# Two mixture-of-experts feed-forward layers around a gated scan-and-convolution token mixer

A Trainium2 kernel in raw Bass, and a series of changes to it. Each change is traced through the code, then its result is given.

The kernel normalizes 2048 tokens in four chunks of 512, keeps each row as a high and a low float16 half, and multiplies in three passes to recover precision. Each feed-forward layer runs a shared expert, routes tokens to 64 experts, and walks 32 expert pairs: GpSimd gathers 128 token rows, TensorE transposes and multiplies them, ScalarE and VectorE apply the activation and the gate, and GpSimd scatter-adds the result into two DRAM planes. Between the two layers stands a mixing block with a running sum, a three-tap convolution and gates. Weights, gathered rows and results rotate through small rings (`W`, `W1`, `XG`, `XD`, `HT2`, `YO`), and PSUM through pairs of banks (`psT`, `psA`, `psC`). Explicit semaphores order everything: a `full` count for each use of a bank, a `free` count for its release, and counters such as `h_ready` and `w_split` between engines.

## The inputs

The reference program's inputs, by name, type and shape:

~~~text
L0_attn_x: float32 [8, 256, 256]
L0_attn_Wu: float32 [256, 256]
L0_attn_bu: float32 [256]
L0_attn_Wv: float32 [256, 256]
L0_attn_bv: float32 [256]
L0_attn_Wg1: float32 [64, 256]
L0_attn_bg1: float32 [64]
L0_attn_Wg2: float32 [256, 64]
L0_attn_bg2: float32 [256]
L0_attn_conv_w: float32 [256, 1, 3]
L0_attn_conv_b: float32 [256]
L0_ffn_gate_w: float32 [64, 256]
L0_ffn_e_bias: float32 [64]
L0_ffn_w1: float32 [64, 128, 256]
L0_ffn_w2: float32 [64, 256, 128]
L0_ffn_shared_up_w: float32 [512, 256]
L0_ffn_shared_down_w: float32 [256, 512]
~~~

## The kernel

This version passes the check below. Parts that the changes do not touch are left out, as marked.

~~~python
from contextlib import ExitStack
import concourse.bass as bass
from concourse import mybir
ALU = mybir.AluOpType
ACT = mybir.ActivationFunctionType
AX = mybir.AxisListType
F32 = mybir.dt.float32
BF16 = mybir.dt.bfloat16
F16 = mybir.dt.float16
U32 = mybir.dt.uint32
P = 128
EPS = 1e-5
TOPK = 6
NGRP = 8
TOPG = 4
CAP = 64
ROUTE_SCALE = 2.5
HALF = 0.5
FAR = 1e30
PASSES = ((0, 0), (1, 0), (0, 1))
def build(nc, x, wexp, ebias, wsplit, sdown, wu, wg2, convb, vecs, consts, keys, out):
    T, D = x.shape
    NT = T // P
    KD = D // P
    E = wexp.shape[1]
    I = P
    SH = sdown.shape[1] * P
    HB = SH // P
    GS = E // NGRP
    NP = E // 2
    assert 2 * CAP == P
    CH = 512
    NC = T // CH
    TC = CH // P
    L = 256
    SEQ = CH // L
    DH = wg2.shape[0]
    HT = T // 2
    CHAINS = 2
    WR = 7
    SR = 4
    XR = 8
    SW = L + 2
    XGW = D + E
    NLN = 3
    with ExitStack() as ctx:
        def sb(name, shape, dt=F32):
            return ctx.enter_context(nc.sbuf_tensor(name, shape, dt))
        def sem(name):
            return ctx.enter_context(nc.semaphore(name))
        X = sb("X", [P, NT, D])
        XF = sb("XF", [P, TC, D])
        XN = sb("XN", [P, NT, 2, D], F16)
        XT = sb("XT", [P, 2, KD, T // L * SW + 2], F16)
        S = sb("S", [P, 2, 2 * D])
        HID = sb("HID", [P, 2, HB, CH])
        W = sb("W", [P, WR, 2, KD * I + D])
        W1 = sb("W1", [P, SR, 2, 2, KD * I], F16)
        XG = sb("XG", [P, XR, XGW])
        XD = sb("XD", [P, 3, 2 * KD * P], F16)
        RH = sb("RH", [P, 3, P])
        HT2 = sb("HT2", [P, 3, P])
        YO = sb("YO", [P, 4, D])
        GC = sb("GC", [P, 4])
        GJ = sb("GJ", [P, 4, 2])
        SCR = sb("SCR", [P, 10112])
        raw = HID[:, :, :, :].rearrange("p a b c -> p (a b c)")[:, 0:wsplit.shape[1] + 3 * KD * P]
        w16 = sb("w16", [P, 2, raw.shape[1]], F16)
        sd = sb("sd", [P, HB, D])
        eb = sb("eb", [P, E])
        wus = sb("wus", [P, KD, D])
        cbs = sb("cbs", [1, D])
        cb16 = sb("cb16", [1, 2, D], F16)
        one16 = sb("one16", [1, P], F16)
        wg2s = sb("wg2s", [DH, D])
        vec = sb("vec", [P, vecs.shape[1]])
        cst = sb("cst", [P, consts.shape[1]])
        st = sb("st", [P, NT, 6])
# ... lines 79 to 82 left out
        identb = sb("identb", [P, P], BF16)
        ident16 = sb("ident16", [P, P], F16)
        keyrow = sb("keyrow", [P, HT])
        gidx = sb("gidx", [P, NP], U32)
# ... lines 87 to 89 left out
        def cut(n):
            nonlocal o
            o += n
            return cst[:, o - n:o]
# ... lines 94 to 104 left out
        def half_of(n):
            nonlocal o
            o += KD * n
            return w16[:, :, o - KD * n:o].rearrange("p h (k n) -> p h k n", k=KD)
        gw, su, wu16, wv16, wg16 = half_of(E), half_of(SH), half_of(D), half_of(D), half_of(DH)
        assert o == wsplit.shape[1]
        diag = w16[:, :, o:].rearrange("p h (j k n) -> p h j k n", j=3, k=KD)
        def tokens(half, k, t, n, shift=0):
            b = t // L * SW + 2 + t % L + shift
            if n <= L:
                return XT[:, half, k, b:b + n]
            return XT[:, half, k, b:b + n // L * SW].rearrange("p (s l) -> p s l", l=SW)[:, :, 0:L]
        at = 0
        def take(n):
            nonlocal at
            at += n
            return SCR[:, at - n:at]
        sco = take(NT * E).rearrange("p (t e) -> p t e", e=E)
        scb = take(NT * E).rearrange("p (t e) -> p t e", e=E)
        msk = take(NT * (E + 2)).rearrange("p (t e) -> p t e", e=E + 2)
        rep = take(NT * (E + 2)).rearrange("p (t e) -> p t e", e=E + 2)
        tA = take(NT * E)
        tB = take(NT * E)
        tC = take(NT * E)
        keyA = take(HT)
        keyB = take(HT)
        top = take(NT * 8).rearrange("p (t k) -> p t k", k=8)
        gsc = take(NT * NGRP).rearrange("p (t g) -> p t g", g=NGRP)
        gpen = take(NT * NGRP).rearrange("p (t g) -> p t g", g=NGRP)
        wsum = take(NT)
        wrec = take(NT)
        lst = take(P)
        lstA = take(P)
        lstB = take(P)
        assert at <= 10112
        PL = SCR[:, 0:2 * TC * CHAINS * 2 * D].rearrange("p (b t c d) -> p b t c d", b=2, t=TC, d=D)
        at = 0
        hA = take(CH)
        gT = take(KD * CH).rearrange("p (k t) -> p k t", k=KD)
        ug = take(KD * CH).rearrange("p (k t) -> p k t", k=KD)
        vg = take(KD * CH).rearrange("p (k t) -> p k t", k=KD)
        cum = take(KD * CH).rearrange("p (k t) -> p k t", k=KD)
        go = take(2 * KD * CH).rearrange("p (b k t) -> p b k t", b=2, k=KD)
        psT = [ctx.enter_context(nc.psum_tensor(f"psT{b}", [P, 512], F32)) for b in range(2)]
        psA = [ctx.enter_context(nc.psum_tensor(f"psA{b}", [P, 512], F32)) for b in range(2)]
        psC = [ctx.enter_context(nc.psum_tensor(f"psC{b}", [P, 512], F32)) for b in range(2)]
        psR = [ctx.enter_context(nc.psum_tensor(f"psR{b}", [P, 512], F32)) for b in range(2)]
        YR = 2 * T + 2 * P
        table = nc.dram_tensor("table", [T, XGW], F32)
        planes = [nc.dram_tensor(f"plane{c}", [YR, D], F32) for c in range(CHAINS)]
        x_loaded = [sem(f"x_loaded{g}") for g in range(NC)]
        const_loaded = sem("const_loaded")
        raw_loaded = sem("raw_loaded")
        late_loaded = sem("late_loaded")
        diag_made = sem("diag_made")
# ... lines 160 to 163 left out
        shared_added = sem("shared_added")
        w_hi = sem("w_hi")
        w_split = sem("w_split")
        w_loaded = [sem(f"w_loaded{b}") for b in range(WR)]
        T_full = [sem(f"T_full{b}") for b in range(2)]
        T_free = [sem(f"T_free{b}") for b in range(2)]
        A_full = [sem(f"A_full{b}") for b in range(2)]
        A_free = [sem(f"A_free{b}") for b in range(2)]
        C_full = [sem(f"C_full{b}") for b in range(2)]
        C_free = [sem(f"C_free{b}") for b in range(2)]
        dve_step = sem("dve_step")
# ... lines 175 to 211 left out
        NPAIR = NT // 2
        T_ln = [0, NPAIR + NP, 2 * NPAIR + NP]
        T_ex = [NPAIR, 3 * NPAIR + NP]
        UP = NC * HB
        NA = 3 + 2 * KD * 2 - 2 + 0
        ATT_A = 1 + 3 * KD
        A_up = [0, UP + NP + NC * ATT_A]
        A_ex = [UP, 2 * UP + NP + NC * ATT_A]
        A_att = UP + NP
        C_dn = [0, NPAIR + NP + NPAIR]
        C_ex = [NPAIR, 3 * NPAIR + NP]
        C_att = NPAIR + NP
        def full(sems, n):
            return sems[n % 2], n // 2 + 1
        def scatters(f, i, c):
            return f * len(range(c, NP, CHAINS)) + len(range(c, i, CHAINS))
# ... lines 228 to 233 left out
        def _(sp):
            sp.dma_start(X[:, 0:TC, :], x_t[:, 0:TC, :]).then_inc(x_loaded[0], 16)
            sp.dma_start(cst[:, :], consts).then_inc(const_loaded, 16)
            sp.dma_start(vec[:, :], vecs).then_inc(const_loaded, 16)
            sp.dma_start(X[:, TC:2 * TC, :], x_t[:, TC:2 * TC, :]).then_inc(x_loaded[1], 16)
            sp.dma_start(raw[:, 0:wsplit.shape[1]], wsplit).then_inc(raw_loaded, 16)
            sp.dma_start(cbs[:, :], convb).then_inc(raw_loaded, 16)
            for g in range(2, NC):
                sp.dma_start(X[:, g * TC:(g + 1) * TC, :], x_t[:, g * TC:(g + 1) * TC, :]).then_inc(x_loaded[g], 16)
            for dst, src in ((eb[:, :], ebias), (sd[:, :, :], sdown), (keyrow[:, :], keys), (wus[:, :, :], wu),
                             (wg2s[:, :], wg2)):
                sp.dma_start(dst, src).then_inc(late_loaded, 16)
            def clear_planes(f):
                if f == 0:
                    sp.wait_ge(const_made, 1)
                for c in range(CHAINS):
                    for b in range(2 * (f > 0)):
                        sp.wait_ge(plane_loaded[b], 16 * CHAINS * (NC // 2))
                    dst = planes[c][:, :].rearrange("(p r) d -> p r d", p=P)
                    sp.dma_start(dst, zero[:, None, :].to_broadcast([P, YR // P, D])).then_inc(planes_zero[c], 16)
            def load_weights(f, i):
                n = f * NP + i
                if n >= WR:
                    b, a = divmod(n - WR, NP)
                    sp.wait_ge(*full(C_full, C_ex[b] + a))
                    sp.wait_ge(w_split, n - WR + 1)
                sp.dma_start(W[:, n % WR, :, :], wexp[:, 2 * i:2 * i + 2, :]).then_inc(w_loaded[n % WR], 16)
            for f in range(2):
                for g in range(NC):
                    sp.wait_ge(xn_ready, (2 * f * NC) + g + 1)
                    sp.dma_start(table_t[:, g * TC:(g + 1) * TC, 0:D],
                                 XN[:, g * TC:(g + 1) * TC, :, :].rearrange("p t h d -> p t (h d)").bitcast(F32)
                                 ).then_inc(xn_stored, 16)
                for q in range(WR):
                    load_weights(f, q)
                if f == 0:
                    clear_planes(0)
                sp.wait_ge(gates_ready, f + 1)
                sp.dma_start(table_t[:, :, D:XGW], tB.rearrange("p (t e) -> p t e", e=E)).then_inc(gates_stored, 16)
                sp.wait_ge(list_split, f + 1)
                sp.dma_start(lst[0:CAP, CAP:P], lst[CAP:P, 0:CAP]).then_inc(list_joined, 16)
                for q in range(WR, NP):
                    load_weights(f, q)
                for g in range(NC):
                    n = f * NC + g
                    b = n % 2
                    for c in range(CHAINS):
                        sp.wait_ge(scattered[c], 16 * scatters(f, NP, c))
                    if g >= 2:
                        sp.wait_ge(plane_used, n - 1)
                    elif f == 0:
                        pass
                    for c in range(CHAINS):
                        sp.dma_start(PL[:, b, :, 2 * c:2 * c + 2, :],
                                     plane_t[c][:, g * TC:(g + 1) * TC, :].rearrange("p t (c d) -> p t c d", c=2)
                                     ).then_inc(plane_loaded[b], 16)
                if f == 0:
                    clear_planes(1)
            for g in range(NC):
                sp.wait_ge(x_final, g + 1)
                sp.dma_start(out_t[:, g * TC:(g + 1) * TC, :], X[:, g * TC:(g + 1) * TC, :]).then_inc(out_stored, 16)
            sp.wait_ge(out_stored, 16 * NC)
        @block.gpsimd
        def _(pool):
# ... lines 298 to 302 left out
            def roots(ln, g):
                pool.wait_ge(mean_var, ln * NC + g + 1)
                pool.tensor_tensor(rstd[:, g * TC:(g + 1) * TC], mv[:, g * TC:(g + 1) * TC, 1], mh[:, :],
                                   ALU.pow).then_inc(rstd_ready, 1)
            def low_half(ln, g):
                pool.wait_ge(xhi_ready, ln * NC + g + 1)
                pool.tensor_tensor(XN[:, g * TC:(g + 1) * TC, 1, :], XF[:, :, :], XN[:, g * TC:(g + 1) * TC, 0, :],
                                   ALU.subtract).then_inc(xn_ready, 1)
# ... lines 311 to 319 left out
            for f in range(2):
# ... lines 321 to 328 left out
                def gather(i):
                    n = f * NP + i
                    if n >= XR:
                        pool.wait_ge(*full(T_full, T_ex[f] + i - XR if i >= XR else T_ex[0] + NP - XR + i))
                        pool.wait_ge(gc_ready, n - XR + 1)
                    pool.indirect_dma_start(XG[:, n % XR, :], None, table[:, :],
                                            bass.IndirectOffsetOnAxis(ap=gidx[:, i:i + 1], axis=0),
                                            bounds_check=T - 1, oob_is_err=False).then_inc(gathered[n % XR], 16)
# ... lines 337 to 340 left out
                for i in range(NP):
# ... lines 342 to 347 left out
                    pool.indirect_dma_start(planes[c][:, :], bass.IndirectOffsetOnAxis(ap=sidx[:, i:i + 1], axis=0),
                                            YO[:, n % 4, :], None, bounds_check=YR - 1, oob_is_err=True,
                                            compute_op=ALU.add).then_inc(scattered[c], 16)
                    if i + XR < NP:
# ... lines 352 to 358 left out
        def _(pe):
            def products(out, lhsT, rhs, ks, first=True, last=True):
                todo = [(a, b, k) for a, b in PASSES for k in range(ks)]
                for i, (a, b, k) in enumerate(todo):
                    mm = pe.matmul(out, lhsT(a, k), rhs(b, k), start=first and i == 0, stop=last and i == len(todo) - 1)
                return mm
            def layernorm_T(ln, g):
                pe.wait_ge(xn_ready, ln * NC + g + 1)
                for q in range(g * TC // 2, (g + 1) * TC // 2):
                    n = T_ln[ln] + q
                    if n >= 2:
                        pe.wait_ge(T_free[n % 2], n // 2)
                    pt = psT[n % 2][:, :].bitcast(F16)
                    for h in range(2):
                        for k in range(KD):
# ... lines 374 to 377 left out
            def logits(f, g):
                for q in range(g * TC // 2, (g + 1) * TC // 2):
                    pe.wait_ge(xt_ready, 2 * f * NPAIR + q + 1)
                    for j in (2 * q, 2 * q + 1):
                        mm = products(psR[j // 8][:, j % 8 * E:(j % 8 + 1) * E], lambda h, k: tokens(h, k, j * P, P),
                                      lambda h, k: gw[:, h, k, :], KD)
                    mm.then_inc(logits_ready, 1)
            def up(f, c):
                for h in range(HB):
                    n = A_up[f] + c * HB + h
                    if n >= 2:
                        pe.wait_ge(A_free[n % 2], n // 2)
                    products(psA[n % 2][:, :], lambda a, k: su[:, a, k, h * P:(h + 1) * P],
                             lambda b, k: tokens(b, k, c * CH, CH), KD).then_inc(A_full[n % 2], 1)
            def down(f, c):
                pe.wait_ge(hid_ready, f * UP + (c + 1) * HB)
                for q in range(TC // 2):
                    n = C_dn[f] + c * TC // 2 + q
                    if n >= 2:
                        pe.wait_ge(C_free[n % 2], n // 2)
                    for j in range(2):
                        tt = (2 * q + j) * P
                        for h in range(HB):
                            mm = pe.matmul(psC[n % 2][:, j * D:(j + 1) * D], HID[:, c % 2, h, tt:tt + P], sd[:, h, :],
                                           start=(h == 0), stop=(h == HB - 1))
                    mm.then_inc(C_full[n % 2], 1)
            def mask_T(f):
                pe.wait_ge(mask_ready, f + 1)
                pb = psR[0][:, :].bitcast(BF16)
                for t in range(NT // 2):
                    mm = pe.transpose(pb[:, t * P:(t + 1) * P], maskb[:, t, :, :].rearrange("p h e -> p (h e)"), identb[:, :])
                mm.then_inc(maskT_ready, 1)
            def key_slots(f):
                pe.wait_ge(slots_ready, f + 1)
                for h in range(2):
                    mm = pe.matmul(psR[1][h * CAP:(h + 1) * CAP, 0:NP], lstB[0:E, 0:CAP], sel[0:E, h * NP:(h + 1) * NP],
                                   start=True, stop=True)
                mm.then_inc(keyslot_ready, 1)
            def turn(f, i):
                n = f * NP + i
                pe.wait_ge(gathered[n % XR], 16 * (n // XR + 1))
                u = T_ex[f] + i
                pe.wait_ge(T_free[u % 2], u // 2)
                pt, rows = psT[u % 2][:, :].bitcast(F16), XG[:, n % XR, 0:D].bitcast(F16)
                for b in range(2 * KD):
                    mm = pe.transpose(pt[:, b * P:(b + 1) * P], rows[:, b * P:(b + 1) * P], ident16[:, :])
                mm.then_inc(T_full[u % 2], 1)
            def first(f, i):
                n = f * NP + i
                pe.wait_ge(w_split, n + 1)
                pe.wait_ge(xd_ready, n + 1)
                u = A_ex[f] + i
                pe.wait_ge(A_free[u % 2], u // 2)
                for s in range(2):
                    mm = products(psA[u % 2][:, s * CAP:(s + 1) * CAP],
                                  lambda a, k: W1[:, n % SR, a, s, k * I:(k + 1) * I],
                                  lambda b, k: XD[:, n % 3, (b * KD + k) * P + s * CAP:(b * KD + k) * P + (s + 1) * CAP], KD)
                mm.then_inc(A_full[u % 2], 1)
            def second(f, i):
                n = f * NP + i
                pe.wait_ge(h_ready, n + 1)
                u = C_ex[f] + i
                pe.wait_ge(C_free[u % 2], u // 2)
                for s in range(2):
                    mm = pe.matmul(psC[u % 2][s * CAP:(s + 1) * CAP, 0:D], HT2[:, n % 3, s * CAP:(s + 1) * CAP],
                                   W[:, n % WR, s, KD * I:], start=True, stop=True)
                mm.then_inc(C_full[u % 2], 1)
            def ffn(f):
                up(f, 0)
                up(f, 1)
                mask_T(f)
                down(f, 0)
                up(f, 2)
                down(f, 1)
                up(f, 3)
                down(f, 2)
                down(f, 3)
                key_slots(f)
                for s in range(NP + 3):
                    if s < NP:
                        turn(f, s)
                    if 1 <= s <= NP:
                        first(f, s - 1)
                    if s >= 3:
                        second(f, s - 3)
            def attention(c):
                n = [A_att + c * ATT_A]
                def slot():
                    u = n[0]
                    n[0] += 1
                    pe.wait_ge(A_free[u % 2], u // 2)
                    return u
                pe.wait_ge(xt_ready, NPAIR + (c + 1) * TC // 2)
                u = slot()
                products(psA[u % 2][0:DH, :], lambda a, k: wg16[:, a, k, :], lambda b, k: tokens(b, k, c * CH, CH),
                         KD).then_inc(A_full[u % 2], 1)
                pe.wait_ge(hA_ready, c + 1)
                for r in range(KD):
                    u = slot()
                    pe.matmul(psA[u % 2][:, :], wg2s[:, r * P:(r + 1) * P], hA[0:DH, :],
                              start=True, stop=True).then_inc(A_full[u % 2], 1)
                for w in (wu16, wv16):
                    for r in range(KD):
                        u = slot()
                        products(psA[u % 2][:, :], lambda a, k: w[:, a, k, r * P:(r + 1) * P],
                                 lambda b, k: tokens(b, k, c * CH, CH), KD).then_inc(A_full[u % 2], 1)
            def att_project(c):
                pe.wait_ge(go_ready, c + 1)
                for q in range(TC // 2):
                    u = C_att + c * TC // 2 + q
                    pe.wait_ge(C_free[u % 2], u // 2)
                    for j in range(2):
# ... lines 490 to 493 left out
                        for k in range(KD):
                            for tap in range(3):
                                products(psC[u % 2][:, j * D + k * P:j * D + (k + 1) * P],
                                         lambda a, _: tokens(a, k, c * CH + tt, P, tap - 1),
                                         lambda b, _: diag[:, b, tap, k, :], 1, False, False)
                        for r in range(KD):
                            mm = pe.matmul(psC[u % 2][:, j * D:(j + 1) * D], go[:, c % 2, r, tt:tt + P],
                                           wus[:, r, :], start=False, stop=(r == KD - 1))
                    mm.then_inc(C_full[u % 2], 1)
            pe.wait_ge(dve_step, 2)
            for g in range(NC):
# ... lines 505 to 522 left out
        def _(act):
            steps = [0]
            def link(ins):
                steps[0] += 1
                ins.then_inc(act_step, 1)
                act.wait_ge(act_step, steps[0])
            def high_half(ln, g):
                act.wait_ge(xf_ready, ln * NC + g + 1)
                act.activation(XN[:, g * TC:(g + 1) * TC, 0, :], XF[:, :, :], ACT.Copy).then_inc(xhi_ready, 1)
            def xt_copy(ln, g):
                for q in range(g * TC // 2, (g + 1) * TC // 2):
                    n = T_ln[ln] + q
                    act.wait_ge(*full(T_full, n))
                    act.copy(XT[:, :, :, q * SW + 2:(q + 1) * SW].rearrange("p h k l -> p (h k) l").bitcast(F32),
                             psT[n % 2][:, :].rearrange("p (a t) -> p a t", a=2 * KD)).then_inc(xt_ready, 1)
                    act.wait_ge(xt_ready, ln * NPAIR + q + 1)
                    act.nop().then_inc(T_free[n % 2], 1)
            def hidden(f, c):
                for h in range(HB):
                    n = A_up[f] + c * HB + h
                    act.wait_ge(*full(A_full, n))
                    if h == 0 and f * NC + c >= 2:
                        pass
                    link(act.activation(HID[:, c % 2, h, :], psA[n % 2][:, :], ACT.Relu))
                    act.nop().then_inc(A_free[n % 2], 1)
                    act.activation(HID[:, c % 2, h, :], HID[:, c % 2, h, :], ACT.Square).then_inc(hid_ready, 1)
            def shared_out(f, c):
                for q in range(TC // 2):
                    n = C_dn[f] + c * TC // 2 + q
                    act.wait_ge(*full(C_full, n))
                    z = f * NPAIR + c * TC // 2 + q
                    if z >= 2:
                        act.wait_ge(shared_added, z - 1)
                    act.activation(S[:, z % 2, :], psC[n % 2][:, :], ACT.Copy, scale=HALF).then_inc(shared_ready, 1)
                    act.wait_ge(shared_ready, z + 1)
                    act.nop().then_inc(C_free[n % 2], 1)
            def ffn(f):
                act.wait_ge(logits_ready, (f + 1) * NPAIR)
                for h in range(2):
                    ins = act.activation(sco[:, h * 8:(h + 1) * 8, :],
                                         psR[h][:, :].rearrange("p (t e) -> p t e", e=E), ACT.Sigmoid)
                    ins.then_inc(scores_ready, 1)
                hidden(f, 0)
                hidden(f, 1)
                shared_out(f, 0)
                hidden(f, 2)
                shared_out(f, 1)
                hidden(f, 3)
                shared_out(f, 2)
                shared_out(f, 3)
                def relu(i):
                    n = f * NP + i
                    u = A_ex[f] + i
                    act.wait_ge(*full(A_full, u))
                    if n >= 3:
                        act.wait_ge(h_ready, n - 2)
                    act.activation(RH[:, n % 3, :], psA[u % 2][:, 0:P], ACT.Relu).then_inc(relu_ready, 1)
                    act.wait_ge(relu_ready, n + 1)
                    act.nop().then_inc(A_free[u % 2], 1)
                def gated(i):
                    n = f * NP + i
                    u = C_ex[f] + i
                    act.wait_ge(*full(C_full, u))
                    act.wait_ge(gc_ready, n + 1)
                    if n >= 4:
                        b, a = divmod(n - 4, NP)
                        act.wait_ge(scattered[a % CHAINS], 16 * (scatters(b, a, a % CHAINS) + 1))
                    act.activation(YO[:, n % 4, :], psC[u % 2][:, 0:D], ACT.Copy, scale=GC[:, n % 4:n % 4 + 1]
                                   ).then_inc(yo_ready, 1)
                    act.wait_ge(yo_ready, n + 1)
                    act.nop().then_inc(C_free[u % 2], 1)
                def weights_hi(i):
                    m = f * NP + i
                    act.wait_ge(w_loaded[m % WR], 16 * (m // WR + 1))
                    if m >= SR:
                        b, a = divmod(m - SR, NP)
                        act.wait_ge(*full(A_full, A_ex[b] + a))
                    act.activation(W1[:, m % SR, 0, :, :], W[:, m % WR, :, 0:KD * I], ACT.Copy).then_inc(w_hi, 1)
                weights_hi(0)
                weights_hi(1)
                for s in range(NP + 3):
                    if 1 <= s <= NP:
                        relu(s - 1)
                    if s >= 3:
                        gated(s - 3)
                    if s + 2 < NP:
                        weights_hi(s + 2)
            def attention(c):
                n = A_att + c * ATT_A
                act.wait_ge(*full(A_full, n))
                act.activation(hA[0:DH, :], psA[n % 2][0:DH, :], ACT.Relu, bias=bg1).then_inc(hA_ready, 1)
                act.wait_ge(hA_ready, c + 1)
                act.nop().then_inc(A_free[n % 2], 1)
                if c >= 1:
                    act.wait_ge(uv_used, 4 * c)
                for r in range(KD):
                    u = n + 1 + r
                    act.wait_ge(*full(A_full, u))
                    act.activation(gT[:, r, :], psA[u % 2][:, :], ACT.Sigmoid, bias=bg2[:, r:r + 1]).then_inc(gT_ready, 1)
                    act.wait_ge(gT_ready, c * KD + r + 1)
                    act.nop().then_inc(A_free[u % 2], 1)
            for g in range(NC):
                high_half(0, g)
                if g == 0:
                    act.wait_ge(raw_loaded, 32)
                    act.wait_ge(diag_made, 1)
                    act.activation(w16[:, 0, :], raw, ACT.Copy).then_inc(hi_made, 1)
                    act.activation(cb16[:, 0, :], cbs[:, :], ACT.Copy).then_inc(hi_made, 1)
                    act.wait_ge(const_made, 2)
                if g:
# ... lines 633 to 650 left out
        def _(dve):
            steps = [0]
            def link(ins):
                steps[0] += 1
                ins.then_inc(dve_step, 1)
                dve.wait_ge(dve_step, steps[0])
            def stats(ln, g):
                for j in range(g * TC, (g + 1) * TC):
                    ins = dve.bn_stats(st[:, j, :], X[:, j, :])
                link(ins)
                for j in range(g * TC, (g + 1) * TC):
                    ins = dve.bn_aggr(mv[:, j, :], st[:, j, :])
                link(ins)
                s = mv[:, g * TC:(g + 1) * TC, 1]
                dve.tensor_scalar(s, s, EPS, None, ALU.add).then_inc(mean_var, 1)
            def normal(ln, g):
# ... lines 667 to 670 left out
                if ln:
                    n = T_ln[ln - 1] + (g + 1) * TC // 2 - 1
                    dve.wait_ge(*full(T_full, n))
                    if ln == 1:
                        dve.wait_ge(xn_stored, 16 * NC)
# ... lines 676 to 687 left out
            def router(f):
                v4 = lambda a: a.rearrange("p (t g s) -> p (t g) s", g=NGRP, s=GS)
                dve.wait_ge(scores_ready, 2 * f + 2)
                dve.wait_ge(late_loaded, 16 * 5)
# ... lines 692 to 694 left out
                NG = NT * NGRP
# ... lines 696 to 715 left out
                B = [P, NT, NGRP, NGRP]
                other = gsc[:, :, None, :].to_broadcast(B)
                mine = gsc[:, :, :, None].to_broadcast(B)
                g4 = lambda z: z.rearrange("p (t g s) -> p t g s", g=NGRP, s=NGRP)
                low = lower.rearrange("p (g s) -> p g s", s=NGRP)
                dve.tensor_tensor(g4(tA), other, mine, ALU.is_gt)
# ... lines 722 to 739 left out
                link(dve.tensor_tensor(tC, tA, sco[:, :, :].rearrange("p t e -> p (t e)"), ALU.mult))
                t3 = lambda z: z.rearrange("p (t e) -> p t e", e=E)
                link(dve.tensor_reduce(wsum, t3(tC), AX.X, ALU.add))
                link(dve.tensor_scalar(wsum, wsum, 1e-20, None, ALU.add))
# ... lines 744 to 773 left out
            def experts(f):
                def xd(i):
                    n = f * NP + i
                    u = T_ex[f] + i
                    dve.wait_ge(*full(T_full, u))
                    if n >= 3:
                        m = A_ex[f] + i - 3 if i >= 3 else A_ex[0] + NP - 3 + i
                        dve.wait_ge(*full(A_full, m))
                    dve.tensor_copy(XD[:, n % 3, :].bitcast(F32), psT[u % 2][:, 0:KD * P]).then_inc(xd_ready, 1)
                    if n >= 4:
                        dve.wait_ge(yo_ready, n - 3)
                    dve.tensor_tensor_reduce(out=GJ[:, n % 4, :], in0=XG[:, n % XR, D + 2 * i:D + 2 * i + 2], in1=parity,
                                             scale=1.0, scalar=0.0, op0=ALU.mult, op1=ALU.add,
                                             accum_out=GC[:, n % 4:n % 4 + 1]).then_inc(gc_ready, 1)
                    dve.wait_ge(xd_ready, n + 1)
                    dve.nop().then_inc(T_free[u % 2], 1)
                def square(i):
                    n = f * NP + i
                    dve.wait_ge(relu_ready, n + 1)
                    if n >= 3:
                        m = C_ex[f] + i - 3 if i >= 3 else C_ex[0] + NP - 3 + i
                        dve.wait_ge(*full(C_full, m))
                    dve.tensor_tensor(HT2[:, n % 3, :], RH[:, n % 3, :], RH[:, n % 3, :], ALU.mult).then_inc(h_ready, 1)
                def weights_lo(i):
                    m = f * NP + i
                    dve.wait_ge(w_hi, m + 1)
                    dve.tensor_tensor(W1[:, m % SR, 1, :, :], W[:, m % WR, :, 0:KD * I], W1[:, m % SR, 0, :, :],
                                      ALU.subtract).then_inc(w_split, 1)
                weights_lo(0)
                weights_lo(1)
                for s in range(NP + 2):
                    if s < NP:
                        xd(s)
                    if s >= 2:
                        square(s - 2)
                    if s + 2 < NP:
                        weights_lo(s + 2)
            def combine(f, g):
                n = f * NC + g
                b = n % 2
                gs = slice(g * TC, (g + 1) * TC)
                dve.wait_ge(shared_added, f * NPAIR + (g + 1) * TC // 2)
                dve.wait_ge(plane_loaded[b], 16 * CHAINS * (n // 2 + 1))
                for c in range(2 * CHAINS):
                    ins = dve.tensor_tensor(X[:, gs, :], X[:, gs, :], PL[:, b, :, c, :], ALU.add)
                    if c < 2 * CHAINS - 1 or f == 0:
                        link(ins)
                if f:
                    ins.then_inc(x_final, 1)
                    dve.wait_ge(x_final, g + 1)
                dve.nop().then_inc(plane_used, 1)
            def attention(c):
                n = A_att + c * ATT_A
                dve.wait_ge(gT_ready, KD * (c + 1))
                for z, (dst, b) in enumerate(((ug, bu), (vg, bv))):
                    for r in range(KD):
                        u = n + 1 + KD + z * KD + r
                        dve.wait_ge(*full(A_full, u))
                        link(dve.scalar_tensor_tensor(out=dst[:, r, :], in0=psA[u % 2][:, :], scalar=b[:, r:r + 1],
                                                      in1=gT[:, r, :], op0=ALU.add, op1=ALU.mult))
                        dve.nop().then_inc(A_free[u % 2], 1)
                        dve.nop().then_inc(uv_used, 1)
                for r in range(KD):
                    for s in range(SEQ):
                        ins = dve.tensor_tensor_scan(cum[:, r, s * L:(s + 1) * L], ones, ug[:, r, s * L:(s + 1) * L],
                                                     0.0, ALU.mult, ALU.add)
                link(ins)
                if c >= 2:
                    dve.wait_ge(*full(C_full, C_att + (c - 1) * TC // 2 - 1))
                dve.tensor_tensor(go[:, c % 2, :, :], cum[:, :, :], vg[:, :, :], ALU.mult).then_inc(go_ready, 1)
            def att_residual(c):
                for q in range(TC // 2):
                    u = C_att + c * TC // 2 + q
                    j = c * TC + 2 * q
                    dve.wait_ge(*full(C_full, u))
                    link(dve.tensor_tensor(X[:, j:j + 2, :], X[:, j:j + 2, :],
                                           psC[u % 2][:, :].rearrange("p (t d) -> p t d", d=D), ALU.add))
                    dve.nop().then_inc(C_free[u % 2], 1)
# ... lines 852 to 876 left out
def kernel(L0_attn_x, L0_attn_Wu, L0_attn_bu, L0_attn_Wv, L0_attn_bv, L0_attn_Wg1, L0_attn_bg1, L0_attn_Wg2,
# ... lines 878 to 882 left out
    def blocks(w):
        w = np.asarray(w)
        return np.ascontiguousarray(w.reshape(-1, P, w.shape[1]).transpose(1, 0, 2))
    x = np.asarray(L0_attn_x)
    B, L, D = x.shape
    T = B * L
    w1, w2 = np.asarray(L0_ffn_w1), np.asarray(L0_ffn_w2)
    E, I, _ = w1.shape
    KD = D // P
    w1l = w1.transpose(2, 0, 1).reshape(KD, P, E, I).transpose(1, 2, 0, 3).reshape(P, E, KD * I)
    w2l = w2.transpose(2, 0, 1)
    wexp = np.ascontiguousarray(np.concatenate([w1l, w2l], axis=2))
    col = lambda v: np.asarray(v).reshape(KD, P).T
    cw = np.asarray(L0_attn_conv_w)[:, 0, :]
    bg1 = np.asarray(L0_attn_bg1)
# ... lines 898 to 903 left out
    NP = E // 2
# ... lines 905 to 912 left out
    arrays = {
        "x": np.ascontiguousarray(x.reshape(T, D)), "wexp": wexp,
        "ebias": np.ascontiguousarray(np.broadcast_to(np.asarray(L0_ffn_e_bias)[None, :], (P, E))),
        "wsplit": np.ascontiguousarray(np.concatenate(
# ... lines 917 to 924 left out
    args = [nc.dram_tensor(n, a.shape, mybir.dt.from_np(a.dtype), kind="ExternalInput").ap() for n, a in arrays.items()]
    out = nc.dram_tensor("out", (T, D), F32, kind="ExternalOutput").ap()
# ... lines 927 to 930 left out
~~~

## The check

Each version is built for the chip and then run in the instruction-level simulator with its race detector on. The run must end, and the outputs must be finite and agree with the reference within bounds. A version can fail by a data race (a PSUM bank conflict among them), a semaphore race, a deadlock, NaN or inf, wrong values, a read of memory that it has not written, or a refusal by the build. The simulator fills memory that was never written with NaN and refuses most reads of bytes that still belong to an earlier tile.

## Change 1, to the kernel above

~~~diff
--- before.py
+++ after.py
@@ -453,13 +453,13 @@
                 down(f, 2)
                 down(f, 3)
                 key_slots(f)
-                for s in range(NP + 3):
+                for s in range(NP + 2):
                     if s < NP:
                         turn(f, s)
                     if 1 <= s <= NP:
                         first(f, s - 1)
-                    if s >= 3:
-                        second(f, s - 3)
+                    if s >= 2:
+                        second(f, s - 2)
             def attention(c):
                 n = [A_att + c * ATT_A]
                 def slot():
~~~

The change has the tensor engine issue `second` two steps behind `turn` instead of three, and shortens that loop in `ffn` from `NP + 3` to `NP + 2` steps. Two things are to be checked: whether the `h_ready` count awaited by `second(f, s - 2)` can be reached without tensor-engine work queued behind it, and whether `C_free` is signalled by `gated` in time for each `psC` reuse.

`second(f, i)` now stands in tensor step i + 2, behind `turn(i + 2)` and `first(i + 1)`, and its `h_ready` count comes from `square(i)`. Ahead of that on the vector engine, `xd(i + 2)` needs `turn(i + 2)`, `first(i - 1)` and `gated(i - 2)`, hence `second(i - 2)`. `weights_lo(i + 3)` needs `weights_hi(i + 3)`, which follows `relu(i)` and `gated(i - 2)` and waits for `first(i - 1)` and, through `load_weights`, `second(i - 4)`. `square(i)` itself needs `first(i)` through `relu(i)`, and `second(i - 3)`. All of these are queued before `second(i)`, so the count is reached.

Use u = `C_ex[f] + i` of `psC` waits for u // 2 signals on `C_free[u % 2]`, the last following use u - 2. For i of 2 or more that is the nop in `gated(i - 2)`, after `act.wait_ge(yo_ready, n + 1)`, so the bank has been read. It follows `relu(i)`, which needs `first(i)` and, through `h_ready`, `square(i - 3)`; it needs `second(i - 2)` itself. All of that is ahead of `second(i)`. For i = 0 and 1 `shared_out` supplies it. The 34 steps issue `second` for pairs 0 to 31.

Verdict: it passes the check.

Result: the version passed the check.

## Change 2, to the kernel above

~~~diff
--- before.py
+++ after.py
@@ -453,7 +453,7 @@
                 down(f, 2)
                 down(f, 3)
                 key_slots(f)
-                for s in range(NP + 3):
+                for s in range(NP + 2):
                     if s < NP:
                         turn(f, s)
                     if 1 <= s <= NP:
~~~

The change shortens the tensor engine's expert loop in `ffn` from `NP + 3` to `NP + 2` steps and leaves the conditions and arguments of `turn`, `first` and `second` as they were. Two things are to be checked: whether `second` is issued for every pair up to `NP - 1`, and whether every `C_full` count that `gated` awaits is reached.

The loop's last step is now s = NP + 1 = 33, and the call is `second(f, s - 3)`. The pairs issued are therefore 0 to 30; `second(0, 31)` is never queued.

The scalar engine's loop still has NP + 3 steps and reaches `gated(31)`. There u = `C_ex[0]` + 31 = 39, so it awaits `C_full[1]` at 39 // 2 + 1 = 20. Odd uses 1 to 37 give 19. The next odd use is 41, in `att_project(0)`, which awaits `go_ready`. The vector engine's `attention(0)` raises that after `gT_ready`, and `gT_ready` comes from the scalar engine's `attention(0)`. That function awaits `psA` use `A_att`, numbered after the first layer's expert uses, so it is queued behind the stuck `gated(31)`. The circle is closed.

The rest stops with it. `gated(31)` alone fills the `YO` row that the scatter of pair 31 sends; `scattered[1]` stays at 15 × 16 = 240 while SP awaits 256, and `combine(0, 0)` never gets its planes.

Verdict: it deadlocks.

Result: the version deadlocked.

~~~text
DeadlockException: Deadlock detected!
simulate(): machine quiescent with 9 timeline(s) still parked — deadlock:
  Core 0: PL waits for ACT, ACT waits for PE, PE waits for PL.
  Core 0: PL is stuck at I-668 (EventSemaphore, just before kernel.py:348): yo_ready (Sem169) is 31 and must be >= 32. ACT I-4603 (Activation, kernel.py:590) would add 1, but comes 1 instruction after I-4602, where ACT is stuck; 32 more instructions would add to it.
  Core 0: ACT is stuck at I-4602 (EventSemaphore, just before kernel.py:590): C_full1 (Sem131) is 19 and must be >= 20. PE I-2468 (Matmult, kernel.py:500) would add 1, but comes 224 instructions after I-2221, where PE is stuck; 22 more instructions would add to it.
[cut]
~~~

## Change 3, on top of change 1

~~~diff
--- before.py
+++ after.py
@@ -37,8 +37,8 @@
     DH = wg2.shape[0]
     HT = T // 2
     CHAINS = 2
-    WR = 7
-    SR = 4
+    EW = 4
+    WR = 3
     XR = 8
     SW = L + 2
     XGW = D + E
@@ -54,8 +54,8 @@
         XT = sb("XT", [P, 2, KD, T // L * SW + 2], F16)
         S = sb("S", [P, 2, 2 * D])
         HID = sb("HID", [P, 2, HB, CH])
-        W = sb("W", [P, WR, 2, KD * I + D])
-        W1 = sb("W1", [P, SR, 2, 2, KD * I], F16)
+        W = sb("W", [P, WR, EW, KD * I + D])
+        W1 = sb("W1", [P, 3, 2, EW, KD * I], F16)
         XG = sb("XG", [P, XR, XGW])
         XD = sb("XD", [P, 3, 2 * KD * P], F16)
         RH = sb("RH", [P, 3, P])
@@ -251,13 +251,13 @@
                         sp.wait_ge(plane_loaded[b], 16 * CHAINS * (NC // 2))
                     dst = planes[c][:, :].rearrange("(p r) d -> p r d", p=P)
                     sp.dma_start(dst, zero[:, None, :].to_broadcast([P, YR // P, D])).then_inc(planes_zero[c], 16)
-            def load_weights(f, i):
-                n = f * NP + i
+            def load_weights(f, q):
+                n = f * (E // EW) + q
                 if n >= WR:
-                    b, a = divmod(n - WR, NP)
-                    sp.wait_ge(*full(C_full, C_ex[b] + a))
+                    b, a = divmod(n - WR, E // EW)
+                    sp.wait_ge(*full(C_full, C_ex[b] + (a + 1) * EW // 2 - 1))
                     sp.wait_ge(w_split, n - WR + 1)
-                sp.dma_start(W[:, n % WR, :, :], wexp[:, 2 * i:2 * i + 2, :]).then_inc(w_loaded[n % WR], 16)
+                sp.dma_start(W[:, n % WR, :, :], wexp[:, q * EW:(q + 1) * EW, :]).then_inc(w_loaded[n % WR], 16)
             for f in range(2):
                 for g in range(NC):
                     sp.wait_ge(xn_ready, (2 * f * NC) + g + 1)
@@ -272,7 +272,7 @@
                 sp.dma_start(table_t[:, :, D:XGW], tB.rearrange("p (t e) -> p t e", e=E)).then_inc(gates_stored, 16)
                 sp.wait_ge(list_split, f + 1)
                 sp.dma_start(lst[0:CAP, CAP:P], lst[CAP:P, 0:CAP]).then_inc(list_joined, 16)
-                for q in range(WR, NP):
+                for q in range(WR, E // EW):
                     load_weights(f, q)
                 for g in range(NC):
                     n = f * NC + g
@@ -424,23 +424,27 @@
                 mm.then_inc(T_full[u % 2], 1)
             def first(f, i):
                 n = f * NP + i
-                pe.wait_ge(w_split, n + 1)
+                w = (n * 2) // EW
+                pe.wait_ge(w_split, w + 1)
                 pe.wait_ge(xd_ready, n + 1)
                 u = A_ex[f] + i
                 pe.wait_ge(A_free[u % 2], u // 2)
                 for s in range(2):
+                    e = (2 * i + s) % EW
                     mm = products(psA[u % 2][:, s * CAP:(s + 1) * CAP],
-                                  lambda a, k: W1[:, n % SR, a, s, k * I:(k + 1) * I],
+                                  lambda a, k: W1[:, w % 3, a, e, k * I:(k + 1) * I],
                                   lambda b, k: XD[:, n % 3, (b * KD + k) * P + s * CAP:(b * KD + k) * P + (s + 1) * CAP], KD)
                 mm.then_inc(A_full[u % 2], 1)
             def second(f, i):
                 n = f * NP + i
+                w = (n * 2) // EW
                 pe.wait_ge(h_ready, n + 1)
                 u = C_ex[f] + i
                 pe.wait_ge(C_free[u % 2], u // 2)
                 for s in range(2):
+                    e = (2 * i + s) % EW
                     mm = pe.matmul(psC[u % 2][s * CAP:(s + 1) * CAP, 0:D], HT2[:, n % 3, s * CAP:(s + 1) * CAP],
-                                   W[:, n % WR, s, KD * I:], start=True, stop=True)
+                                   W[:, w % WR, e, KD * I:], start=True, stop=True)
                 mm.then_inc(C_full[u % 2], 1)
             def ffn(f):
                 up(f, 0)
@@ -591,22 +595,21 @@
                                    ).then_inc(yo_ready, 1)
                     act.wait_ge(yo_ready, n + 1)
                     act.nop().then_inc(C_free[u % 2], 1)
-                def weights_hi(i):
-                    m = f * NP + i
+                def weights_hi(q):
+                    m = f * (E // EW) + q
                     act.wait_ge(w_loaded[m % WR], 16 * (m // WR + 1))
-                    if m >= SR:
-                        b, a = divmod(m - SR, NP)
-                        act.wait_ge(*full(A_full, A_ex[b] + a))
-                    act.activation(W1[:, m % SR, 0, :, :], W[:, m % WR, :, 0:KD * I], ACT.Copy).then_inc(w_hi, 1)
+                    if m >= 3:
+                        b, a = divmod(m - 3, E // EW)
+                        act.wait_ge(*full(A_full, A_ex[b] + (a + 1) * EW // 2 - 1))
+                    act.activation(W1[:, m % 3, 0, :, :], W[:, m % WR, :, 0:KD * I], ACT.Copy).then_inc(w_hi, 1)
                 weights_hi(0)
-                weights_hi(1)
-                for s in range(NP + 3):
-                    if 1 <= s <= NP:
-                        relu(s - 1)
-                    if s >= 3:
-                        gated(s - 3)
-                    if s + 2 < NP:
-                        weights_hi(s + 2)
+                for s in range(NP + 1):
+                    if s % 2 == 0 and s // 2 + 1 < E // EW:
+                        weights_hi(s // 2 + 1)
+                    if s < NP:
+                        relu(s)
+                    if s >= 1:
+                        gated(s - 1)
             def attention(c):
                 n = A_att + c * ATT_A
                 act.wait_ge(*full(A_full, n))
@@ -794,20 +797,19 @@
                         m = C_ex[f] + i - 3 if i >= 3 else C_ex[0] + NP - 3 + i
                         dve.wait_ge(*full(C_full, m))
                     dve.tensor_tensor(HT2[:, n % 3, :], RH[:, n % 3, :], RH[:, n % 3, :], ALU.mult).then_inc(h_ready, 1)
-                def weights_lo(i):
-                    m = f * NP + i
+                def weights_lo(q):
+                    m = f * (E // EW) + q
                     dve.wait_ge(w_hi, m + 1)
-                    dve.tensor_tensor(W1[:, m % SR, 1, :, :], W[:, m % WR, :, 0:KD * I], W1[:, m % SR, 0, :, :],
+                    dve.tensor_tensor(W1[:, m % 3, 1, :, :], W[:, m % WR, :, 0:KD * I], W1[:, m % 3, 0, :, :],
                                       ALU.subtract).then_inc(w_split, 1)
                 weights_lo(0)
-                weights_lo(1)
-                for s in range(NP + 2):
+                for s in range(NP + 1):
+                    if s % 2 == 0 and s // 2 + 1 < E // EW:
+                        weights_lo(s // 2 + 1)
                     if s < NP:
                         xd(s)
-                    if s >= 2:
-                        square(s - 2)
-                    if s + 2 < NP:
-                        weights_lo(s + 2)
+                    if s >= 1:
+                        square(s - 1)
             def combine(f, g):
                 n = f * NC + g
                 b = n % 2
~~~

The change loads and splits expert weights four at a time, with three slots each in `W` and `W1`, and reorders the scalar and vector engines' expert loops. Two things are to be checked: whether the waits on `C_full`, `A_full` and `w_split` cover every reader of a `W` or `W1` slot before it is overwritten, and whether the reordered loops' waits form no cycle.

Slot n % 3 of `W` last held group n - 3, read by `weights_hi`, `weights_lo` and `second`. `load_weights` awaits `w_split` at n - 2, which that group's `weights_lo` raises after awaiting `w_hi`, and `C_full` of the group's second pair. Matmuls complete in program order (the Trainium skill, "TensorE: Matmul & The Clock Gate"), so both pairs are done. A `W1` slot is read by `weights_lo` and `first`; `weights_hi` awaits `A_full` of the second pair, whose `first` had awaited `w_split`. Every reader is covered.

Tensor step s holds `turn(s)`, `first(s - 1)` and `second(s - 2)`. It awaits vector work through `xd(s - 1)` and `square(s - 2)`, and scalar work through `relu(s - 3)` and `gated(s - 4)`. Scalar step s - 1, `relu(s - 1)` and `gated(s - 2)`, needs tensor step s. At even s `weights_hi(s // 2 + 1)` follows, needing `first(s - 3)` and, through its load, `second(s - 3)`. Vector step s then runs `weights_lo(s // 2 + 1)`, `xd(s)` and `square(s - 1)`. Each wait points backwards in this sequence, so no cycle forms.

Verdict: it passes the check.

Result: the version passed the check.
